# A change to a kernel

A Trainium2 kernel in raw Bass. Each change is traced through the code before it is run; then its result is given, and at the end why.

## The inputs

From the reference program:

~~~python
kernel_name = 'mk_gnn_ffn_d1_gnn_r64_27c195'
_drawn_inputs = setup_inputs
def setup_inputs(seed: int=0):
    np.random.seed(seed)
    _w = jnp.asarray
    def _rec_inputs():
        import jax
        import jax.numpy as jnp
        _gk = jax.random.key(seed)
        x = -0.0003713 + 1 * jax.random.normal(jax.random.fold_in(_gk, 1), (50000, 256), jnp.float32)
        src = jax.random.randint(jax.random.fold_in(_gk, 2), (25000,), 0, 50000, jnp.int32)
        dst = jax.random.randint(jax.random.fold_in(_gk, 3), (25000,), 0, 50000, jnp.int32)
        _o = jnp.argsort(dst, stable=True)
        src = src[_o]
        dst = dst[_o]
        edge_weight = 0.00107675 + 0.999702 * jax.random.normal(jax.random.fold_in(_gk, 12), (25000,), jnp.float32)
        return (x, src, dst, edge_weight)
    x, src, dst, edge_weight = _rec_inputs()
    def _L0_gnn_setup():
        import jax, jax.numpy as jnp
        import numpy as np
        N = 50000
        NNZ = 12500
        D = 256
        key = jax.random.key(seed)
        k1, k2, k3, k4 = jax.random.split(key, 4)
        m = jax.random.normal(k1, (N, D), dtype=jnp.float32)
        row = jnp.sort(jax.random.randint(k2, (NNZ,), 0, N))
        col = jax.random.randint(k3, (NNZ,), 0, N)
        vals = jax.random.normal(k4, (NNZ,), dtype=jnp.float32)
        return {'m': m, 'row': row, 'col': col, 'vals': vals}
    _L0_gnn_all = _L0_gnn_setup()
    _L0_gnn_in = {k: v for k, v in _L0_gnn_all.items() if k in ()}
    del _L0_gnn_all
    def _L0_ffn_setup():
        import math
        import jax, jax.numpy as jnp
        import numpy as np
        CAPACITY_FACTOR = 1.25
        key = jax.random.key(seed)
        ks = jax.random.split(key, 5)
        B, L, D, F, E = (8, 128, 256, 1024, 8)
        h = jax.random.normal(ks[0], (B, L, D), dtype=jnp.float32)
        gate_w = jax.random.normal(ks[1], (D, E), dtype=jnp.float32) * 0.02
        gate_b = jnp.zeros((E,), dtype=jnp.float32)
        w1 = jax.random.normal(ks[2], (E, D, F), dtype=jnp.float32) * (1.0 / math.sqrt(D))
        b1 = jnp.zeros((E, F), dtype=jnp.float32)
        w2 = jax.random.normal(ks[3], (E, F, D), dtype=jnp.float32) * (1.0 / math.sqrt(F))
        b2 = jnp.zeros((E, D), dtype=jnp.float32)
        return {'h': h, 'gate_w': gate_w, 'gate_b': gate_b, 'w1': w1, 'b1': b1, 'w2': w2, 'b2': b2}
    _L0_ffn_all = _L0_ffn_setup()
    _L0_ffn_in = {k: v for k, v in _L0_ffn_all.items() if k in ('gate_w', 'gate_b', 'w1', 'b1', 'w2', 'b2')}
    del _L0_ffn_all
    return {'x': x, 'src': src, 'dst': dst, 'edge_weight': edge_weight, 'L0_ffn_gate_w': _L0_ffn_in['gate_w'], 'L0_ffn_gate_b': _L0_ffn_in['gate_b'], 'L0_ffn_w1': _L0_ffn_in['w1'], 'L0_ffn_b1': _L0_ffn_in['b1'], 'L0_ffn_w2': _L0_ffn_in['w2'], 'L0_ffn_b2': _L0_ffn_in['b2']}
def setup_inputs(seed=0):
    import zlib
    import numpy as np
    out = dict(_drawn_inputs(seed))
    spreads = {'L0_ffn_gate_b': (0.0, 0.1), 'L0_ffn_b1': (0.0, 0.742), 'L0_ffn_b2': (0.0, 0.524)}
    factors = {}
    for name, (base, spread) in spreads.items():
        noise = np.random.default_rng([zlib.crc32(name.encode()), seed]).standard_normal(out[name].shape)
        drawn = base * np.exp(spread * noise) if base else spread * noise
        out[name] = jnp.asarray(drawn.astype(out[name].dtype))
    for name, factor in factors.items():
        out[name] = (out[name] * factor).astype(out[name].dtype)
    return out
~~~

## The kernel

This version passes the check below. Parts that the changes do not touch are left out, as marked.

~~~python
import math
from contextlib import ExitStack
import concourse.bass as bass
from concourse import mybir
ALU = mybir.AluOpType
ACT = mybir.ActivationFunctionType
AX = mybir.AxisListType
F32 = mybir.dt.float32
F32R = mybir.dt.float32r
F16 = mybir.dt.float16
I32 = mybir.dt.int32
U8 = mybir.dt.uint8
P = 128
G = 8
STEP = G * P
EPS = 1e-5
# ... lines 17 to 23 stand in the diff
    def inc(self):
        self.n += 1
        return 1
    def now(self):
        return self.base + self.n
HOLD = 6
INPUTS = 3
def steps(eng, total, unroll, body):
    for r in range(unroll):
        body(0, r)
    with eng.Fori(1, total // unroll) as i:
        for r in range(unroll):
            body(i, r)
    for r in range(total % unroll):
        body(total // unroll, r)
def edge_and_constants(nc, ctx, t):
    x, src, dst, weight = t["x"], t["src"], t["dst"], t["weight"]
    agg = t["agg"]
    N, D = x.shape
    M = src.shape[0]
    S = -(-M // STEP)
    LAST = S - 1
    REPEATED = S * STEP - M
    assert REPEATED < STEP and LAST % HOLD == 0
    def base_of(i, r):
        return M - STEP if (isinstance(i, int) and HOLD * i + r == LAST) else i * (HOLD * STEP) + r * STEP
    def sb(name, shape, dt):
        return ctx.enter_context(nc.sbuf_tensor(name, shape, dt))
    def sem(name):
        return ctx.enter_context(nc.semaphore(name))
# ... lines 54 to 63 left out
    earlier = sb("earlier", [P, 2, G, P], F16)
    stats = sb("e_stats", [P, G, 6], F32)
    mv = sb("e_mv", [P, 2, G, 2], F32)
    std = sb("e_std", [P, 2, G], F32)
    rstd = sb("e_rstd", [P, 2, G], F32)
    offset = sb("e_offset", [P, 2, G], F32)
# ... lines 70 to 74 left out
    shift = sb("shift", [P, G], F32)
    target = sb("target", [P, HOLD, G], I32)
    ones, before, ident, eps = t["ones"], t["before"], t["ident"], t["eps"]
    ps_sum = ctx.enter_context(nc.psum_tensor("ps_sum", [P, G, D], F32))
    ps_cnt = ctx.enter_context(nc.psum_tensor("ps_cnt", [P, 512], F32))
    weights_loaded = sem("weights_loaded")
    set_up = sem("set_up")
    pool_set = sem("pool_set")
# ... lines 83 to 87 left out
    stats_ready = sem("e_stats_ready")
    std_ready = sem("e_std_ready")
# ... lines 90 to 96 left out
    step = sem("e_step")
    BANKS = G * D // 512
    PER_BANK = G // BANKS
    AHEAD = HOLD - 1
    turn = lambda i, r: (HOLD // INPUTS) * i + r // INPUTS
# ... lines 102 to 105 left out
    with nc.Block() as block:
        @block.sync
        def _(sp):
            def load(i, r):
                s, h = HOLD * i + r, r % INPUTS
                if not (isinstance(i, int) and s < INPUTS):
                    sp.wait_ge(edge_done, s + 1 - INPUTS)
                b = base_of(i, r)
                sp.dma_start(dst_col[:, h, :], row_view(dst[bass.ds(b, STEP)])).then_inc(idx_loaded[h], 16)
                sp.dma_start(src_col[:, h, :], row_view(src[bass.ds(b, STEP)])).then_inc(idx_loaded[h], 16)
                sp.dma_start(w_col[:, h, :], row_view(weight[bass.ds(b, STEP)])).then_inc(idx_loaded[h], 16)
                sp.dma_start(src_row[:, h, :], src[bass.ds(b, STEP)].partition_broadcast(P))\
                    .then_inc(idx_loaded[h], 16)
            steps(sp, S, HOLD, load)
            w1, w2, raw = t["w1"], t["w2"], t["raw"]
            WF = raw.shape[1] // 2
# ... lines 122 to 195 left out
            def body(i, r):
                s, h, q = HOLD * i + r, r % 2, r % INPUTS
                zero(i)
                act.wait_ge(stats_ready, s + 1)
                act.activation(std[:, h, :], mv[:, h, :, 1], ACT.Sqrt, bias=eps[:, 0:1]).then_inc(std_ready, 1)
                zero(i)
                act.wait_ge(scale_ready, s + 1)
                if not (isinstance(i, int) and s < 2):
                    act.wait_ge(msg_ready, s - 1)
                for c in range(G):
                    last = act.activation(norm16[:, h, c, :], rows[:, q, c, :], ACT.Identity,
                                          bias=offset[:, h, c:c + 1], scale=rstd[:, h, c:c + 1])
                last.then_inc(norm_done, 1)
                if not (isinstance(i, int) and i == 0):
                    act.wait_ge(added[r], 16 * G * i)
                for b in range(BANKS):
                    zero(i)
                    act.wait_ge(summed, BANKS * s + b + 1)
                    part = slice(b * PER_BANK, (b + 1) * PER_BANK)
                    act.activation(sums[:, r, part, :], ps_sum[:, part, :], ACT.Copy).then_inc(sums_out, 1)
# ... lines 216 to 218 left out
        def _(v):
# ... lines 220 to 225 left out
            SET, PER = 1, 6
# ... lines 227 to 231 left out
            def body(i, r):
# ... lines 233 to 248 left out
                if isinstance(i, int) and s == LAST and REPEATED:
                    assert REPEATED % G == 0
                    v.wait_ge(step, n.now())
                    v.memset(w32[0:REPEATED // G, h, :], 0.0).then_inc(step, 1)
                    n.base += 1
                if not (isinstance(i, int) and s < 2):
                    v.wait_ge(summed, BANKS * (s - 1))
                masks(h, q, range(G // 2))
                v.wait_ge(std_ready, s + 1)
                v.reciprocal(rstd[:, h, :], std[:, h, :]).then_inc(step, n.inc())
                masks(h, q, range(G // 2, G // 2 + 1))
                v.wait_ge(step, n.now())
                v.scalar_tensor_tensor(out=offset[:, h, :], in0=mv[:, h, :, 0], scalar=-1.0, in1=rstd[:, h, :],
                                       op0=ALU.mult, op1=ALU.mult).then_inc(scale_ready, 1)
                masks(h, q, range(G // 2 + 1, G)).then_inc(step, n.inc())
                v.wait_ge(step, n.now())
                for c in range(G):
                    last = v.tensor_tensor(earlier[:, h, c, :],
                                           same[:, h, c, :].rearrange("j (p a) -> j a p", a=G)[:, c, :],
                                           before[:], ALU.mult)
                last.then_inc(masks_ready, 1)
                v.wait_ge(norm_done, s + 1)
                for c in range(G):
                    last = v.tensor_scalar(msg[:, h, c, :], norm16[:, h, c, :], w32[:, h, c:c + 1], None, ALU.mult)
                last.then_inc(msg_ready, 1)
                v.wait_ge(counted, s + 1)
                v.scalar_tensor_tensor(out=shift[:], in0=ps_cnt[:, 0:G], scalar=0.5, in1=shift[:],
                                       op0=ALU.is_gt, op1=ALU.mult).then_inc(step, n.inc())
                v.wait_ge(step, n.now())
                if not (isinstance(i, int) and i == 0):
                    v.wait_ge(added[r], 16 * G * i)
                v.tensor_tensor(target[:, r, :], shift[:], srcf[:, h, :], ALU.add).then_inc(edge_done, 1)
# ... lines 281 to 283 left out
        def _(pe):
            def body(i, r):
# ... lines 286 to 288 left out
                if not (isinstance(i, int) and s == 0):
                    pe.wait_ge(edge_done, s)
                for c in range(G):
                    for b in range(c):
                        pe.matmul(ps_cnt[:, c:c + 1], seen(b, c), ones[:, 0:1], start=(b == 0), stop=False)
                    last = pe.matmul(ps_cnt[:, c:c + 1], earlier[:, h, c, :], ones[:, 0:1],
                                     start=(c == 0), stop=True)
                last.then_inc(counted, 1)
                pe.wait_ge(msg_ready, s + 1)
                for k in range(BANKS):
                    if not (isinstance(i, int) and s == 0):
                        pe.wait_ge(sums_out, BANKS * (s - 1) + k + 1)
                    for c in range(k * PER_BANK, (k + 1) * PER_BANK):
                        for b in range(G):
                            last = pe.matmul(ps_sum[:, c, :], seen(b, c), msg[:, h, b, :],
                                             start=(b == 0), stop=(b == G - 1))
                    last.then_inc(summed, 1)
            steps(pe, S, HOLD, body)
def route_tokens(nc, ctx, t):
    x, agg, slots, out = t["x"], t["agg"], t["slots"], t["out"]
    gate_w, gate_b = t["gate_w"], t["gate_b"]
    N, D = x.shape
# ... lines 311 to 386 stand in the diff
    gated = sem("gated")
    hot_ready = sem("hot_ready")
    ranked = sem("ranked")
    slot_ready = sem("slot_ready")
# ... lines 391 to 399 stand in the diff
            sp.dma_start(gw[:], gate_w.rearrange("(k p) e -> p k e", p=P)).then_inc(consts, 16)
# ... lines 401 to 441 stand in the diff
            pool.affine_select(out=fresh[:], in_=fresh[:], compare_op=ALU.is_ge, fill=0.0, base=-REPEATED,
# ... lines 443 to 450 stand in the diff
                        out=slots[:, :], out_offset=bass.IndirectOffsetOnAxis(ap=slot_i[:, r, g:g + 1], axis=0),
                        in_=rec[:, r, g, :], in_offset=None, bounds_check=E * QUEUE - 1, oob_is_err=False,
                    ).then_inc(sent[r], 16)
            steps(pool, S, RING, body)
            for r in range(RING):
# ... lines 456 to 487 stand in the diff
                pe.wait_ge(hot_ready, s + 1)
# ... lines 489 to 495 stand in the diff
                              hot[:, q, g, :].unsqueeze(1).broadcast_to([P, G - 1 - g, E]),
                              start=False, stop=False, skip_group_check=True)
                for g in range(G):
# ... lines 499 to 668 stand in the diff
            v.scalar_tensor_tensor(out=halves[:], in0=halves[:], scalar=2.0, in1=count[:],
                                   op0=ALU.add, op1=ALU.subtract).then_inc(step, n.inc())
# ... lines 671 to 689 stand in the diff
            v.tensor_copy(half_unit[:], wholes[:])
# ... lines 691 to 698 stand in the diff
    first_unit, first_row, first_blank = t["first_unit"], t["first_row"], t["first_blank"]
    half_unit, half_row = t["half_unit"], t["half_row"]
    E, D, F = w1.shape
    N = out.shape[0]
    W = slots.shape[1]
    QUEUE, UNIT, UMAX = t["QUEUE"], t["UNIT"], t["UMAX"]
    KD, KF = D // P, F // P
    SUB = UNIT // P
    WF = KD * F
    assert KF * D == WF and E >= 6 and E % 2 == 0
    BLANK = UNIT + UNIT // 2
    HUGE = 1e4
    LEAD, KEEP = 2, 4
    def sb(name, shape, dt):
        return ctx.enter_context(nc.sbuf_tensor(name, shape, dt))
    def sem(name):
        return ctx.enter_context(nc.semaphore(name))
    raw, whi, wlo = t["raw"], t["whi"], t["wlo"]
# ... lines 717 to 719 left out
    b2b = sb("b2b", [P, E, D], F32)
    b2e = sb("b2e", [P, D], F32)
    rec = sb("u_rec", [P, SUB, W], F32)
    own = sb("own_rec", [P, 2, SUB, W], F32)
    x1 = sb("u_x1", [P, SUB, D], F32)
    keep = sb("keep", [P, KEEP, SUB, D], F32)
    blank = sb("blank", [P, BLANK // P, W], F32)
    token = sb("u_token", [P, SUB], I32)
# ... lines 728 to 740 left out
    ident = t["ident"]
    ps_T = ctx.enter_context(nc.psum_tensor("u_T", [P, KD, UNIT], F32))
    ps_H = ctx.enter_context(nc.psum_tensor("u_H", [P, 2, UNIT], F32))
    ps_Y = ctx.enter_context(nc.psum_tensor("u_Y", [P, SUB, 512], F32))
# ... lines 745 to 754 left out
    split = sem("split")
# ... lines 756 to 762 left out
    turned = sem("u_turned")
# ... lines 764 to 772 left out
    kept = sem("u_kept")
    step = sem("u_step")
# ... lines 775 to 795 left out
    with nc.Block() as block:
# ... lines 797 to 805 left out
            def load(u, row):
                sp.dma_start(rec[:], slots[bass.ds(row, UNIT), :].rearrange("(s p) w -> p s w", p=P))\
                    .then_inc(rec_loaded, 16)
# ... lines 809 to 850 left out
            pool.sem_inc(split, SEED["split"])
# ... lines 852 to 894 left out
            act.sem_inc(kept, SEED["kept"])
# ... lines 896 to 929 left out
        def _(v):
# ... lines 931 to 938 left out
            PER = 6
            def normalise(u):
                v.wait_ge(gathered, 16 * SUB * (u + 1))
                v.tensor_copy(own[:, u % 2], rec[:])
                if not isinstance(u, int):
                    v.wait_ge(turned, u)
                for s in range(SUB):
                    last = v.tensor_scalar(hn[:, s, :], x1[:, s, :], rec[:, s, MEAN:MEAN + 1],
                                           rec[:, s, RSTD:RSTD + 1], ALU.subtract, ALU.mult)
                last.then_inc(hn_ready, 1)
# ... lines 949 to 1037 left out
    N, D = x.shape
    E = gate_w.shape[1]
    C = max(1, math.ceil(CAPACITY_FACTOR * N / E))
    UNIT = 4 * P
    UMAX = -(-C // UNIT)
    QUEUE = (UMAX + 1) * UNIT
# ... lines 1044 to 1047 left out
    t["agg"] = nc.dram_tensor("agg", (AGG, D), F16, kind="Internal").ap()
    t["slots"] = nc.dram_tensor("slots", (E * QUEUE, W), F32, kind="Internal").ap()
    with ExitStack() as outer:
        t["ident"] = outer.enter_context(nc.sbuf_tensor("ident", [P, P], F32))
        t["before"] = outer.enter_context(nc.sbuf_tensor("before", [P, P], F16))
        t["ones"] = outer.enter_context(nc.sbuf_tensor("ones", [P, P], F16))
        t["eps"] = outer.enter_context(nc.sbuf_tensor("eps", [P, 1], F32))
# ... lines 1055 to 1058 left out
        t["raw"] = outer.enter_context(nc.sbuf_tensor("raw", [P, 2 * WF], F32))
        with ExitStack() as ctx:
            edge_and_constants(nc, ctx, t)
        t["whi"] = outer.enter_context(nc.sbuf_tensor("whi", [P, 2, 2 * WF], F32R))
        t["wlo"] = outer.enter_context(nc.sbuf_tensor("wlo", [P, 2, 2 * WF], F32R))
# ... lines 1064 to 1083 left out
~~~

## The check

Each version is built for the chip and then run in the instruction-level simulator with its race detector on. The run must end, and the outputs must be finite and agree with the reference within bounds. A version can fail by a data race, a semaphore race, a deadlock, NaN or inf, wrong values, a read of memory that it has not written, or a refusal by the build. The simulator fills memory that was never written with NaN and refuses most reads of bytes that still belong to an earlier tile.

## Change 1, to the kernel above

~~~diff
--- before.py
+++ after.py
@@ -17,7 +17,8 @@
 CAPACITY_FACTOR = 1.25
 FLAG = float(1 << 20)
 MEAN, RSTD, TOKEN, LOGIT = 0, 1, 2, 3
-RING = 4
+RING = 8
+AGGS = 4
 class Count:
     def __init__(self, base):
         self.base, self.n = base, 0
@@ -311,76 +312,82 @@
     E = gate_w.shape[1]
     KD = D // P
     W = slots.shape[1]
-    C, QUEUE = t["C"], t["QUEUE"]
+    C, QUEUE, UNIT, UMAX = t["C"], t["QUEUE"], t["UNIT"], t["UMAX"]
     S = -(-N // STEP)
     LAST = S - 1
     REPEATED = S * STEP - N
-    assert LAST % RING == 0
+    assert LAST % RING == 0 and RING % AGGS == 0 and S // RING >= 2
     def base_of(i, r):
         s = RING * i + r
         return N - STEP if (isinstance(i, int) and s == LAST) else i * (RING * STEP) + r * STEP
+    def before_of(i, r, back):
+        return (i, r - back) if r >= back else (i - 1, r - back + RING)
     def sb(name, shape, dt):
         return ctx.enter_context(nc.sbuf_tensor(name, shape, dt))
     def sem(name):
         return ctx.enter_context(nc.semaphore(name))
-    xt = sb("xt", [P, 2, G, D], F32)
-    at = sb("at", [P, 2, G, D], F16)
     x1 = sb("x1", [P, RING, G, D], F32)
+    at = sb("at", [P, AGGS, G, D], F16)
     rec = sb("rec", [P, RING, G, W], F32)
     h = sb("h", [P, 2, G, D], F32)
     hT = sb("hT", [P, G * KD, P], F32)
     gw = sb("gw", [P, KD, E], F32)
     gb = sb("gb", [P, E], F32)
+    ident16 = sb("ident16", [P, P], F16)
     stats = sb("t_stats", [P, G, 6], F32)
-    mv = sb("t_mv", [P, 2, G, 2], F32)
     std = sb("t_std", [P, 2, G], F32)
     shift = sb("t_shift", [P, 2, G], F32)
     token_i = sb("token_i", [P, G], I32)
-    token = sb("token", [P, G], F32)
+    token = sb("token", [P, 2, G], F32)
+    stride = sb("stride", [P, 1], F32)
+    repeat = sb("repeat", [P, 1], F32)
     expert_i = sb("expert_i", [P, E], I32)
     expert = sb("expert", [P, E], F32)
     prefer = sb("prefer", [P, E], F32)
-    limit = sb("limit", [P, E], F32)
     fresh = sb("fresh", [P, G], F16)
+    stale = sb("stale", [P, G], F32)
     upto = sb("upto", [P, P], F16)
-    lg = sb("lg", [P, G, E], F32)
     cand = sb("cand", [P, G, E], F32)
     top = sb("top", [P, G], F32)
-    best = sb("best", [P, G], F32)
+    best = sb("best", [P, 2, G], F32)
     hot = sb("hot", [P, 2, G, E], F16)
     place = sb("place", [P, 2, G + 1, E], F32)
-    kept_hot = sb("kept_hot", [P, G, E], F32)
     own = sb("own", [P, G, E], F32)
-    kept = sb("kept", [P, G], F32)
     where = sb("where", [P, G], F32)
+    full = sb("full", [P, G], F32)
     slot_i = sb("slot_i", [P, RING, G], I32)
     ones, before, ident, eps = t["ones"], t["before"], t["ident"], t["eps"]
-    ps_T = ctx.enter_context(nc.psum_tensor("ps_T", [P, G * KD, P], F32))
+    ps_A = ctx.enter_context(nc.psum_tensor("ps_A", [P, G, D], F32))
+    ps_T = ctx.enter_context(nc.psum_tensor("ps_T", [P, 2, 4, P], F32))
     ps_L = ctx.enter_context(nc.psum_tensor("ps_L", [P, 512], F32))
     ps_R = ctx.enter_context(nc.psum_tensor("ps_R", [P, 512], F32))
     logits = ps_L[:, 0:G * E].rearrange("p (g e) -> p g e", g=G)
     ranks = ps_R[:, 0:(G + 1) * E].rearrange("p (g e) -> p g e", g=G + 1)
-    bound_i = sb("bound_i", [1, E, t["UMAX"]], I32)
+    bound_i = sb("bound_i", [1, E, UMAX], I32)
     filled = sb("filled", [1, E], F32)
     queued = sb("queued", [1, E], F32)
-    over = sb("over", [1, E, t["UMAX"]], F32)
+    over = sb("over", [1, E, UMAX], F32)
+    beyond = sb("beyond", [1, E, UMAX], F32)
     count = sb("count", [1, E], F32)
+    wholes = sb("wholes", [1, E], F32)
+    halves = sb("halves", [1, E], F32)
     begin = sb("begin", [1, E + 1], F32)
     offset = sb("offset", [1, E], F32)
-    beyond = sb("beyond", [1, E, t["UMAX"]], F32)
-    wholes = sb("wholes", [1, E], F32)
-    halves = sb("halves", [1, E], F32)
     half_at = sb("half_at", [1, E], F32)
     first_unit, first_row, first_blank = t["first_unit"], t["first_row"], t["first_blank"]
     half_unit, half_row = t["half_unit"], t["half_row"]
     consts = sem("t_consts")
     split = sem("t_split")
     pool_set = sem("t_pool_set")
-    loaded = [sem(f"t_loaded{r}") for r in range(2)]
+    vector_set = sem("t_vector_set")
+    x_loaded = [sem(f"x_loaded{r}") for r in range(RING)]
+    agg_loaded = [sem(f"agg_loaded{r}") for r in range(AGGS)]
+    agg_up = sem("agg_up")
     x1_ready = sem("x1_ready")
     stats_ready = sem("t_stats_ready")
     std_ready = sem("t_std_ready")
     norm_ready = sem("norm_ready")
+    token_next = sem("token_next")
     h_ready = sem("h_ready")
     turned = sem("turned")
     hT_ready = sem("hT_ready")
@@ -391,9 +398,12 @@
     out_written = [sem(f"out_written{r}") for r in range(RING)]
     sent = [sem(f"sent{r}") for r in range(RING)]
     step = sem("t_step")
-    step_b = sem("t_step_b")
+    scaled = sem("t_scaled")
+    chosen = sem("t_chosen")
+    placed = sem("t_placed")
     BANKS = G * KD * P // 512
     PER_BANK = G * KD // BANKS
+    LEAD = 3
     with nc.Block() as block:
         @block.sync
         def _(sp):
@@ -401,41 +411,41 @@
             sp.dma_start(gb[:], gate_b.partition_broadcast(P)).then_inc(consts, 16)
             def load(i, r):
                 s = RING * i + r
-                if not (isinstance(i, int) and s < 2):
-                    sp.wait_ge(x1_ready, s - 1)
                 b = base_of(i, r)
-                sp.dma_start(xt[:, r % 2], x[bass.ds(b, STEP), :].rearrange("(p g) d -> p g d", g=G))\
-                    .then_inc(loaded[r % 2], 16)
-                sp.dma_start(at[:, r % 2], agg[bass.ds(b, STEP), :].rearrange("(p g) d -> p g d", g=G))\
-                    .then_inc(loaded[r % 2], 16)
-            def store(i, r, b):
+                if not (isinstance(i, int) and s < AGGS):
+                    sp.wait_ge(agg_up, s + 1 - AGGS)
+                    sp.nop(nofuse=True)
+                sp.dma_start(at[:, r % AGGS], agg[bass.ds(b, STEP), :].rearrange("(p g) d -> p g d", g=G))\
+                    .then_inc(agg_loaded[r % AGGS], 16)
+                if not (isinstance(i, int) and i == 0):
+                    sp.wait_ge(out_written[r], 16 * i)
+                    sp.nop(nofuse=True)
+                    sp.wait_ge(h_ready, BANKS * (s + 1 - RING))
+                    sp.nop(nofuse=True)
+                sp.dma_start(x1[:, r], x[bass.ds(b, STEP), :].rearrange("(p g) d -> p g d", g=G))\
+                    .then_inc(x_loaded[r], 16)
+            def store(i, r):
                 sp.wait_ge(x1_ready, RING * i + r + 1)
-                sp.dma_start(out[bass.ds(b, STEP), :].rearrange("(p g) d -> p g d", g=G), x1[:, r])\
+                sp.nop(nofuse=True)
+                sp.dma_start(out[bass.ds(base_of(i, r), STEP), :].rearrange("(p g) d -> p g d", g=G), x1[:, r])\
                     .then_inc(out_written[r], 16)
-            load(0, 0)
-            for r in range(1, RING):
-                load(0, r)
-                store(0, r - 1, base_of(0, r - 1))
-            with sp.Fori(1, S // RING) as i:
-                for r in range(RING):
-                    load(i, r)
-                    if r:
-                        store(i, r - 1, base_of(i, r - 1))
-                    else:
-                        store(i - 1, RING - 1, base_of(i - 1, RING - 1))
+            def body(i, r):
+                if not (isinstance(i, int) and RING * i + r < LEAD):
+                    store(*before_of(i, r, LEAD))
+                load(i, r)
+            steps(sp, S, RING, body)
             n = S // RING
-            load(n, 0)
-            store(n - 1, RING - 1, base_of(n - 1, RING - 1))
+            for back in range(LEAD - 1, 0, -1):
+                store(*before_of(n, 0, back))
             sp.wait_ge(out_written[RING - 1], 16 * n)
-            store(n, 0, base_of(n, 0))
+            store(n, 0)
             for r in range(RING):
                 sp.wait_ge(out_written[r], 16 * (n + (r == 0)))
         @block.gpsimd
         def _(pool):
             pool.iota(token_i[:], [[1, G]], base=0, channel_multiplier=G).then_inc(pool_set, 1)
             pool.iota(expert_i[:], [[1, E]], base=0, channel_multiplier=0).then_inc(pool_set, 1)
-            pool.iota(bound_i[:], [[0, E], [t["UNIT"], t["UMAX"]]], base=0, channel_multiplier=0)\
-                .then_inc(pool_set, 1)
+            pool.iota(bound_i[:], [[0, E], [UNIT, UMAX]], base=0, channel_multiplier=0).then_inc(pool_set, 1)
             pool.memset(fresh[:], 1.0).then_inc(pool_set, 1)
             pool.memset(upto[:], 1.0).then_inc(pool_set, 1)
             pool.wait_ge(pool_set, 5)
@@ -443,8 +453,14 @@
                                pattern=[[1, G]], channel_multiplier=G).then_inc(pool_set, 1)
             pool.affine_select(out=upto[:], in_=upto[:], compare_op=ALU.is_ge, fill=0.0, base=0,
                                pattern=[[1, P]], channel_multiplier=-1).then_inc(pool_set, 1)
+            raw, whi, wlo = t["raw"], t["whi"], t["wlo"]
+            pool.tensor_copy(whi[:, 0, :], raw[:]).then_inc(split, 1)
+            pool.wait_ge(split, 1)
+            pool.tensor_tensor(wlo[:, 0, :], raw[:], whi[:, 0, :].bitcast(F32), ALU.subtract).then_inc(split, 1)
             def body(i, r):
-                pool.wait_ge(slot_ready, RING * i + r + 1)
+                s = RING * i + r
+                pool.wait_ge(slot_ready, s + 1)
+                pool.wait_ge(token_next, s + 1)
                 pool.nop(nofuse=True)
                 for g in range(G):
                     pool.indirect_dma_start(
@@ -456,32 +472,65 @@
                 pool.wait_ge(sent[r], 16 * G * (S // RING + (r < S % RING)))
         @block.scalar
         def _(act):
+            act.wait_ge(vector_set, 1)
+            def deviation(i, r):
+                s = RING * i + r
+                act.wait_ge(stats_ready, s + 1)
+                act.activation(std[:, r % 2, :], rec[:, r, :, RSTD], ACT.Sqrt, bias=eps[:, 0:1])\
+                    .then_inc(std_ready, 1)
+            def number(i, r):
+                s = RING * i + r
+                q = r % 2
+                last_step = isinstance(i, int) and s == LAST
+                if not (isinstance(i, int) and i == 0):
+                    act.wait_ge(sent[r], 16 * G * i)
+                if not (isinstance(i, int) and s == 0):
+                    act.wait_ge(token_next, s)
+                act.activation(rec[:, r, :, TOKEN].bitcast(I32), token[:, q, :], ACT.Identity,
+                               bias=repeat[:, 0:1] if last_step else 0.0)
+                act.activation(token[:, 1 - q, :], token[:, q, :], ACT.Identity, bias=stride[:, 0:1])\
+                    .then_inc(token_next, 1)
             def body(i, r):
                 s = RING * i + r
                 q = r % 2
-                act.wait_ge(stats_ready, s + 1)
-                act.activation(std[:, q, :], mv[:, q, :, 1], ACT.Sqrt, bias=eps[:, 0:1]).then_inc(std_ready, 1)
+                number(i, r)
                 act.wait_ge(norm_ready, s + 1)
                 if not (isinstance(i, int) and s < 2):
                     act.wait_ge(turned, BANKS * (s - 1))
                 act.nop(nofuse=True)
+                def normalise(k):
+                    for g in range(k * G // BANKS, (k + 1) * G // BANKS):
+                        last = act.activation(h[:, q, g, :], x1[:, r, g, :], ACT.Identity,
+                                              bias=shift[:, q, g:g + 1], scale=rec[:, r, g, RSTD:RSTD + 1])
+                    last.then_inc(h_ready, 1)
                 def copy(k):
                     if k == 0 and not (isinstance(i, int) and s < 1):
                         act.wait_ge(gated, s)
                     act.wait_ge(turned, BANKS * s + k + 1)
                     part = slice(k * PER_BANK, (k + 1) * PER_BANK)
-                    act.activation(hT[:, part, :], ps_T[:, part, :], ACT.Copy).then_inc(hT_ready, 1)
-                for k in range(BANKS):
-                    for g in range(k * G // BANKS, (k + 1) * G // BANKS):
-                        last = act.activation(h[:, q, g, :], x1[:, r, g, :], ACT.Identity,
-                                              bias=shift[:, q, g:g + 1], scale=rec[:, r, g, RSTD:RSTD + 1])
-                    last.then_inc(h_ready, 1)
-                    if k:
-                        copy(k - 1)
-                copy(BANKS - 1)
+                    act.activation(hT[:, part, :], ps_T[:, k % 2], ACT.Copy).then_inc(hT_ready, 1)
+                normalise(0)
+                normalise(1)
+                copy(0)
+                normalise(2)
+                copy(1)
+                if not (isinstance(i, int) and s == LAST):
+                    deviation(*((i, r + 1) if r + 1 < RING else (i + 1, 0)))
+                normalise(3)
+                copy(2)
+                copy(3)
+            deviation(0, 0)
             steps(act, S, RING, body)
         @block.tensor
         def _(pe):
+            def aggregate(i, r):
+                s = RING * i + r
+                pe.wait_ge(agg_loaded[r % AGGS], 16 * ((RING // AGGS) * i + r // AGGS + 1))
+                if not (isinstance(i, int) and s == 0):
+                    pe.wait_ge(x1_ready, s)
+                for g in range(G):
+                    last = pe.matmul(ps_A[:, g, :], ident16[:], at[:, r % AGGS, g, :], start=True, stop=True)
+                last.then_inc(agg_up, 1)
             def rank(i, r):
                 s = RING * i + r
                 q = r % 2
@@ -489,7 +538,8 @@
                 if not (isinstance(i, int) and s < 1):
                     pe.wait_ge(slot_ready, s)
                 for g in range(G):
-                    pe.matmul(ranks[:, 0:g + 1, :], before[:], hot[:, q, g, :].unsqueeze(1).broadcast_to([P, g + 1, E]),
+                    pe.matmul(ranks[:, 0:g + 1, :], before[:],
+                              hot[:, q, g, :].unsqueeze(1).broadcast_to([P, g + 1, E]),
                               start=(g == 0), stop=False, skip_group_check=True)
                 for g in range(G - 1):
                     pe.matmul(ranks[:, g + 1:G, :], upto[:],
@@ -499,170 +549,173 @@
                     last = pe.matmul(ranks[:, G, :], ones[:], hot[:, q, g, :],
                                      start=False, stop=(g == G - 1), skip_group_check=True)
                 last.then_inc(ranked, 1)
-            def gate(s, k, i):
+            def gate(i, r, k):
+                s = RING * i + r
+                q = r % 2
                 pe.wait_ge(hT_ready, BANKS * s + k + 1)
-                if not (isinstance(i, int) and isinstance(s, int) and s < 1):
-                    pe.wait_ge(hot_ready, s)
-                else:
-                    pe.wait_ge(consts, 32)
+                if k == 0:
+                    if not (isinstance(i, int) and s < 1):
+                        pe.wait_ge(hot_ready, s)
+                    pe.matmul(logits, ident[:], gb[:].unsqueeze(1).broadcast_to([P, G, E]),
+                              start=True, stop=False, skip_group_check=True)
                 for g in range(k * G // BANKS, (k + 1) * G // BANKS):
                     for kd in range(KD):
                         last = pe.matmul(logits[:, g, :], hT[:, g * KD + kd, :], gw[:, kd, :],
-                                         start=(kd == 0), stop=(kd == KD - 1))
+                                         start=False, stop=(kd == KD - 1), skip_group_check=True)
                 if k == BANKS - 1:
                     last.then_inc(gated, 1)
+            def turn(i, r, k):
+                s = RING * i + r
+                q = r % 2
+                pe.wait_ge(h_ready, BANKS * s + k + 1)
+                if not (isinstance(i, int) and s < 1 and k < 2):
+                    pe.wait_ge(hT_ready, BANKS * s + k - 1)
+                for n in range(PER_BANK):
+                    g, kd = divmod(k * PER_BANK + n, KD)
+                    last = pe.transpose(ps_T[:, k % 2, n, :], h[:, q, g, kd * P:(kd + 1) * P], ident[:])
+                last.then_inc(turned, 1)
             def body(i, r):
                 s = RING * i + r
-                q = r % 2
-                for k in range(BANKS):
-                    pe.wait_ge(h_ready, BANKS * s + k + 1)
-                    if not (isinstance(i, int) and s < 1):
-                        pe.wait_ge(hT_ready, BANKS * (s - 1) + k + 1)
-                    for n in range(k * PER_BANK, (k + 1) * PER_BANK):
-                        g, kd = divmod(n, KD)
-                        last = pe.transpose(ps_T[:, n, :], h[:, q, g, kd * P:(kd + 1) * P], ident[:])
-                    last.then_inc(turned, 1)
-                    if k == 1 and not (isinstance(i, int) and s < 1):
-                        rank(*((i, r - 1) if r else (i - 1, RING - 1)))
-                    if k:
-                        gate(s, k - 1, i)
-                gate(s, BANKS - 1, i)
+                if not (isinstance(i, int) and s == LAST):
+                    aggregate(*((i, r + 1) if r + 1 < RING else (i + 1, 0)))
+                turn(i, r, 0)
+                turn(i, r, 1)
+                gate(i, r, 0)
+                turn(i, r, 2)
+                gate(i, r, 1)
+                turn(i, r, 3)
+                gate(i, r, 2)
+                if not (isinstance(i, int) and s == 0):
+                    rank(*before_of(i, r, 1))
+                gate(i, r, 3)
+            pe.wait_ge(vector_set, 1)
+            pe.wait_ge(consts, 32)
+            aggregate(0, 0)
             steps(pe, S, RING, body)
-            rank(LAST // RING, 0)
+            rank(S // RING, 0)
         @block.vector
         def _(v):
+            v.tensor_copy(ident16[:], ident[:])
+            v.memset(stride[:], float(STEP))
+            v.memset(repeat[:], -float(REPEATED))
+            v.memset(place[:, 1, G, :], 0.0)
             v.wait_ge(pool_set, 7)
-            v.tensor_copy(token[:], token_i[:])
+            v.tensor_scalar(stale[:], fresh[:], -FLAG, FLAG, ALU.mult, ALU.add)
             v.tensor_copy(expert[:], expert_i[:]).then_inc(step, 1)
             v.wait_ge(step, 1)
-            v.tensor_scalar(prefer[:], expert[:], -1.0, float(E), ALU.mult, ALU.add)
-            v.tensor_scalar(limit[:], expert[:], float(QUEUE), float(C), ALU.mult, ALU.add)
-            v.tensor_scalar(place[:, 1, G, :], expert[:], float(QUEUE), None, ALU.mult).then_inc(step, 1)
+            v.tensor_scalar(prefer[:], expert[:], -1.0, float(E), ALU.mult, ALU.add).then_inc(step, 1)
             v.wait_ge(step, 2)
-            v.wait_ge(consts, 32)
-            SET, PER_A, PER_B, CHOICE = 2, 4, 12, 6
-            def steps_before(i, r, back):
-                return (i, r - back) if r >= back else (i - 1, r - back + RING)
-            def statistics(i, r, n):
-                s = RING * i + r
-                q = r % 2
-                last_step = isinstance(i, int) and s == LAST
-                v.wait_ge(loaded[q], 32 * ((RING // 2) * i + r // 2 + 1))
-                if not (isinstance(i, int) and i == 0):
-                    v.wait_ge(sent[r], 16 * G * i)
-                    v.wait_ge(out_written[r], 16 * i)
-                v.tensor_tensor(x1[:, r], xt[:, q], at[:, q], ALU.add).then_inc(x1_ready, 1)
-                if not (isinstance(i, int) and s < 2):
-                    slot(*steps_before(i, r, 2), Count((s - 2) * PER_B + CHOICE))
+            v.tensor_copy(token[:, 0, :], token_i[:]).then_inc(vector_set, 1)
+            SET = 2
+            def add(i, r):
+                s = RING * i + r
+                v.wait_ge(agg_up, s + 1)
+                v.wait_ge(x_loaded[r], 16 * (i + 1))
+                v.tensor_tensor(x1[:, r], ps_A[:], x1[:, r], ALU.add).then_inc(x1_ready, 1)
+            def statistics(i, r):
+                s = RING * i + r
                 v.wait_ge(x1_ready, s + 1)
                 for g in range(G):
                     last = v.bn_stats(stats[:, g, :], x1[:, r, g, :])
-                last.then_inc(step, n.inc())
-                if last_step:
-                    v.tensor_scalar(token[:], token[:], -float(REPEATED), None, ALU.add).then_inc(step, n.inc())
-                else:
-                    v.engine_nop().then_inc(step, n.inc())
-                v.wait_ge(step, n.now())
+                last.then_inc(step, 1)
+                if not (isinstance(i, int) and i == 0):
+                    v.wait_ge(sent[r], 16 * G * i)
+                v.wait_ge(step, s + (1 + SET))
                 v.nop(nofuse=True)
                 for g in range(G):
-                    last = v.bn_aggr(mv[:, q, g, :], stats[:, g, :])
+                    last = v.bn_aggr(rec[:, r, g, MEAN:RSTD + 1], stats[:, g, :])
                 last.then_inc(stats_ready, 1)
-            def scales(i, r, n):
+            def scales(i, r):
                 s = RING * i + r
                 q = r % 2
-                v.tensor_copy(rec[:, r, :, TOKEN].bitcast(I32), token[:]).then_inc(step, n.inc())
-                v.wait_ge(step, n.now())
-                v.tensor_scalar(token[:], token[:], float(STEP), None, ALU.add)
-                v.tensor_copy(rec[:, r, :, MEAN], mv[:, q, :, 0])
                 v.wait_ge(std_ready, s + 1)
-                v.reciprocal(rec[:, r, :, RSTD], std[:, q, :]).then_inc(step, n.inc())
-                v.wait_ge(step, n.now())
-                v.scalar_tensor_tensor(out=shift[:, q, :], in0=mv[:, q, :, 0], scalar=-1.0,
-                                       in1=rec[:, r, :, RSTD], op0=ALU.mult, op1=ALU.mult)\
-                    .then_inc(norm_ready, 1)
-                assert n.n == PER_A, n.n
-            def choice(i, r, n):
+                v.reciprocal(rec[:, r, :, RSTD], std[:, q, :]).then_inc(scaled, 1)
+                v.wait_ge(scaled, s + 1)
+                if not (isinstance(i, int) and s < 2):
+                    v.wait_ge(h_ready, BANKS * (s - 1))
+                v.scalar_tensor_tensor(out=shift[:, q, :], in0=rec[:, r, :, MEAN], scalar=-1.0,
+                                       in1=rec[:, r, :, RSTD], op0=ALU.mult, op1=ALU.mult).then_inc(norm_ready, 1)
+            def choice(i, r):
                 s = RING * i + r
                 q = r % 2
+                n = Count(s * 4)
                 last_step = isinstance(i, int) and s == LAST
                 v.wait_ge(gated, s + 1)
-                v.tensor_tensor(lg[:], logits, gb[:].unsqueeze(1).broadcast_to([P, G, E]), ALU.add)\
-                    .then_inc(step_b, n.inc())
-                v.wait_ge(step_b, n.now())
-                v.tensor_reduce(top[:], lg[:], AX.X, ALU.max).then_inc(step_b, n.inc())
-                v.wait_ge(step_b, n.now())
+                v.tensor_reduce(top[:], logits, AX.X, ALU.max).then_inc(chosen, n.inc())
+                v.wait_ge(chosen, n.now())
                 less = rec[:, r, :, LOGIT:LOGIT + E]
-                v.tensor_tensor(less, lg[:], top[:].unsqueeze(2).broadcast_to([P, G, E]), ALU.subtract)\
-                    .then_inc(step_b, n.inc())
-                v.wait_ge(step_b, n.now())
+                v.tensor_tensor(less, logits, top[:].unsqueeze(2).broadcast_to([P, G, E]), ALU.subtract)\
+                    .then_inc(chosen, n.inc())
+                v.wait_ge(chosen, n.now())
                 v.scalar_tensor_tensor(out=cand[:], in0=less, scalar=0.0,
                                        in1=prefer[:].unsqueeze(1).broadcast_to([P, G, E]),
-                                       op0=ALU.is_equal, op1=ALU.mult).then_inc(step_b, n.inc())
-                v.wait_ge(step_b, n.now())
-                v.tensor_reduce(best[:], cand[:], AX.X, ALU.max).then_inc(step_b, n.inc())
-                v.wait_ge(step_b, n.now())
+                                       op0=ALU.is_equal, op1=ALU.mult).then_inc(chosen, n.inc())
+                v.wait_ge(chosen, n.now())
+                v.tensor_reduce(best[:, q, :], cand[:], AX.X, ALU.max).then_inc(chosen, n.inc())
+                v.wait_ge(chosen, n.now())
+                assert n.n == 4
+                first = own[:] if last_step else hot[:, q]
+                pick = v.tensor_tensor(first, cand[:], best[:, q, :].unsqueeze(2).broadcast_to([P, G, E]), ALU.is_equal)
                 if last_step:
-                    v.tensor_tensor(own[:], cand[:], best[:].unsqueeze(2).broadcast_to([P, G, E]), ALU.is_equal)\
-                        .then_inc(step_b, n.inc())
-                    v.wait_ge(step_b, n.now())
-                    v.tensor_tensor(hot[:, q], own[:], fresh[:].unsqueeze(2).broadcast_to([P, G, E]), ALU.mult)\
-                        .then_inc(hot_ready, 1)
-                else:
-                    v.tensor_tensor(hot[:, q], cand[:], best[:].unsqueeze(2).broadcast_to([P, G, E]), ALU.is_equal)\
-                        .then_inc(hot_ready, 1)
-                    v.engine_nop().then_inc(step_b, n.inc())
-            def slot(i, r, n):
+                    pick.then_inc(chosen, 1)
+                    v.wait_ge(chosen, n.now() + 1)
+                    pick = v.tensor_tensor(hot[:, q], own[:], fresh[:].unsqueeze(2).broadcast_to([P, G, E]), ALU.mult)
+                pick.then_inc(hot_ready, 1)
+            def slot(i, r):
                 s = RING * i + r
                 q = r % 2
+                n = Count(s * 4)
+                last_step = isinstance(i, int) and s == LAST
                 v.wait_ge(ranked, s + 1)
                 v.wait_ge(hot_ready, s + 1)
-                v.tensor_tensor(place[:, q], ranks, place[:, 1 - q, G, :].unsqueeze(1).broadcast_to([P, G + 1, E]),
-                                ALU.add).then_inc(step_b, n.inc())
-                v.wait_ge(step_b, n.now())
-                v.tensor_tensor(kept_hot[:], place[:, q, 0:G, :], limit[:].unsqueeze(1).broadcast_to([P, G, E]),
-                                ALU.is_lt)
-                v.tensor_tensor(own[:], place[:, q, 0:G, :], hot[:, q], ALU.mult).then_inc(step_b, n.inc())
-                v.wait_ge(step_b, n.now())
-                v.tensor_tensor(kept_hot[:], kept_hot[:], hot[:, q], ALU.mult).then_inc(step_b, n.inc())
-                v.tensor_reduce(where[:], own[:], AX.X, ALU.add).then_inc(step_b, n.inc())
-                v.wait_ge(step_b, n.now())
-                v.tensor_reduce(kept[:], kept_hot[:], AX.X, ALU.add).then_inc(step_b, n.inc())
-                v.wait_ge(step_b, n.now())
-                v.scalar_tensor_tensor(out=where[:], in0=kept[:], scalar=-FLAG, in1=where[:],
-                                       op0=ALU.mult, op1=ALU.add).then_inc(step_b, n.inc())
-                v.wait_ge(step_b, n.now())
-                v.tensor_scalar(slot_i[:, r, :], where[:], FLAG, None, ALU.add).then_inc(slot_ready, 1)
-                assert n.n == PER_B - CHOICE, n.n
+                v.tensor_tensor(place[:, q], ranks,
+                                place[:, 1 - q, G, :].unsqueeze(1).broadcast_to([P, G + 1, E]),
+                                ALU.add).then_inc(placed, n.inc())
+                v.wait_ge(placed, n.now())
+                v.tensor_tensor(own[:], place[:, q, 0:G, :], hot[:, q], ALU.mult).then_inc(placed, n.inc())
+                v.wait_ge(placed, n.now())
+                v.tensor_reduce(where[:], own[:], AX.X, ALU.add).then_inc(placed, n.inc())
+                v.wait_ge(placed, n.now())
+                v.tensor_scalar(full[:], where[:], float(C), FLAG, ALU.is_ge, ALU.mult)
+                v.scalar_tensor_tensor(out=where[:], in0=best[:, q, :], scalar=-float(QUEUE), in1=where[:],
+                                       op0=ALU.mult, op1=ALU.add).then_inc(placed, n.inc())
+                v.wait_ge(placed, n.now())
+                assert n.n == 4
+                if last_step:
+                    v.tensor_tensor(full[:], full[:], stale[:], ALU.add).then_inc(placed, 1)
+                    v.wait_ge(placed, n.now() + 1)
+                v.scalar_tensor_tensor(out=slot_i[:, r, :], in0=where[:], scalar=float(E * QUEUE), in1=full[:],
+                                       op0=ALU.add, op1=ALU.add).then_inc(slot_ready, 1)
             def body(i, r):
                 s = RING * i + r
-                a = Count(s * PER_A + SET)
-                statistics(i, r, a)
-                scales(i, r, a)
+                add(i, r)
+                statistics(i, r)
+                if not (isinstance(i, int) and s < 2):
+                    slot(*before_of(i, r, 2))
+                scales(i, r)
                 if not (isinstance(i, int) and s == 0):
-                    choice(*steps_before(i, r, 1), Count((s - 1) * PER_B))
+                    choice(*before_of(i, r, 1))
             steps(v, S, RING, body)
-            n = LAST // RING
-            slot(*steps_before(n, 0, 1), Count((LAST - 1) * PER_B + CHOICE))
-            choice(n, 0, Count(LAST * PER_B))
-            slot(n, 0, Count(LAST * PER_B + CHOICE))
-            raw, whi, wlo = t["raw"], t["whi"], t["wlo"]
-            v.tensor_copy(whi[:, 0, :], raw[:]).then_inc(split, 1)
-            n = Count(S * PER_A + SET)
+            n = S // RING
+            slot(*before_of(n, 0, 1))
+            choice(n, 0)
+            slot(n, 0)
+            n = Count(S + SET)
             v.wait_ge(slot_ready, S)
-            v.tensor_tensor(filled[:], place[0:1, LAST % 2, G, :], limit[0:1, :], ALU.min).then_inc(step, n.inc())
+            v.tensor_scalar(queued[:], place[0:1, LAST % 2, G, :], float(C), None, ALU.min).then_inc(step, n.inc())
             v.wait_ge(step, n.now())
-            v.scalar_tensor_tensor(out=queued[:], in0=expert[0:1, :], scalar=-float(QUEUE), in1=filled[:],
-                                   op0=ALU.mult, op1=ALU.add).then_inc(step, n.inc())
-            v.wait_ge(step, n.now())
-            v.tensor_tensor(over[:], queued[:].unsqueeze(2).broadcast_to([1, E, t["UMAX"]]), bound_i[:], ALU.is_gt)\
+            v.scalar_tensor_tensor(out=filled[:], in0=expert[0:1, :], scalar=float(QUEUE), in1=queued[:],
+                                   op0=ALU.mult, op1=ALU.add)
+            v.tensor_tensor(over[:], queued[:].unsqueeze(2).broadcast_to([1, E, UMAX]), bound_i[:], ALU.is_gt)\
                 .then_inc(step, n.inc())
             v.wait_ge(step, n.now())
             v.tensor_reduce(count[:], over[:], AX.X, ALU.add).then_inc(step, n.inc())
-            v.tensor_scalar(queued[:], queued[:], -float(t["UNIT"] // 2), None, ALU.add).then_inc(step, n.inc())
+            v.tensor_scalar(queued[:], queued[:], -float(UNIT // 2), None, ALU.add).then_inc(step, n.inc())
             v.wait_ge(step, n.now())
-            v.tensor_tensor(beyond[:], queued[:].unsqueeze(2).broadcast_to([1, E, t["UMAX"]]), bound_i[:], ALU.is_gt)\
+            v.tensor_tensor(beyond[:], queued[:].unsqueeze(2).broadcast_to([1, E, UMAX]), bound_i[:], ALU.is_gt)\
                 .then_inc(step, n.inc())
             v.tensor_scalar(wholes[:], count[:], -1.0, 1.0, ALU.add, ALU.max).then_inc(step, n.inc())
+            v.memset(begin[:], 0.0)
             v.wait_ge(step, n.now())
             v.tensor_reduce(halves[:], beyond[:], AX.X, ALU.add).then_inc(step, n.inc())
             v.wait_ge(step, n.now())
@@ -671,19 +724,18 @@
             v.wait_ge(step, n.now())
             v.scalar_tensor_tensor(out=count[:], in0=halves[:], scalar=1.0, in1=wholes[:],
                                    op0=ALU.max, op1=ALU.add).then_inc(step, n.inc())
-            v.memset(begin[:], 0.0).then_inc(step, n.inc())
             v.wait_ge(step, n.now())
             for e in range(E):
-                v.scalar_tensor_tensor(out=begin[:, e + 1:e + 2], in0=count[:, e:e + 1], scalar=1.0,
-                                       in1=begin[:, e:e + 1], op0=ALU.max, op1=ALU.add).then_inc(step, n.inc())
+                v.tensor_tensor(begin[:, e + 1:e + 2], count[:, e:e + 1], begin[:, e:e + 1], ALU.add)\
+                    .then_inc(step, n.inc())
                 v.wait_ge(step, n.now())
             v.tensor_tensor(wholes[:], wholes[:], begin[:, 0:E], ALU.add).then_inc(step, n.inc())
             v.tensor_scalar(offset[:], expert[0:1, :], float(QUEUE), None, ALU.mult).then_inc(step, n.inc())
             v.wait_ge(step, n.now())
-            v.scalar_tensor_tensor(out=offset[:], in0=begin[:, 0:E], scalar=-float(t["UNIT"]), in1=offset[:],
+            v.scalar_tensor_tensor(out=offset[:], in0=begin[:, 0:E], scalar=-float(UNIT), in1=offset[:],
                                    op0=ALU.mult, op1=ALU.add).then_inc(step, n.inc())
             v.wait_ge(step, n.now())
-            v.scalar_tensor_tensor(out=half_at[:], in0=wholes[:], scalar=float(t["UNIT"] // 2), in1=offset[:],
+            v.scalar_tensor_tensor(out=half_at[:], in0=wholes[:], scalar=float(UNIT // 2), in1=offset[:],
                                    op0=ALU.mult, op1=ALU.add).then_inc(step, n.inc())
             v.wait_ge(step, n.now())
             v.tensor_copy(first_unit[:], begin[:])
@@ -691,8 +743,6 @@
             v.tensor_copy(half_row[:], half_at[:])
             v.tensor_copy(first_row[:], offset[:])
             v.tensor_copy(first_blank[:], filled[:]).then_inc(step, n.inc())
-            v.wait_ge(split, 1)
-            v.tensor_tensor(wlo[:, 0, :], raw[:], whi[:, 0, :].bitcast(F32), ALU.subtract)
 def run_experts(nc, ctx, t):
     slots, out = t["slots"], t["out"]
     w1, b1, w2, b2 = t["w1"], t["b1"], t["w2"], t["b2"]
~~~

### Trace

1. Hunks in order.
- `RING` 4 to 8; new `AGGS = 4`.
- SBUF: `xt`, `mv`, `lg`, `limit`, `kept*` go; `x1`, `rec`, `slot_i` get 8 slots, `at` 4; new `ident16`, `stride`, `repeat`, `stale`, `full`; `token` and `best` get 2 slots. PSUM: new `ps_A`, smaller `ps_T`. New semaphores `vector_set`, `x_loaded`, `agg_loaded`, `agg_up`, `token_next`.
- `step_b` becomes `scaled`, `chosen`, `placed`; `LEAD = 3`.
- SP: x loads straight into `x1`; stores run LEAD steps behind.
- Pool: takes the `whi`/`wlo` split; the scatter also waits on `token_next`.
- ACT: new `deviation` and `number`; `copy` reads `ps_T[:, k % 2]`.
- PE: new `aggregate`; the bias enters `logits` by matmul; `turn` alternates two banks.
- DVE: new set-up, `add`, `bn_aggr` into `rec`, new `slot` arithmetic, reworked tail; `v.memset(begin[:], 0.0)` moves up and loses its increment.

2. Numbers. N = 50000, STEP = 1024, S = 49, LAST = 48, REPEATED = 176, S // RING = 6. The assert holds: 48 % 8 = 0, 8 % 4 = 0, 6 >= 2. BANKS = 4, PER_BANK = 4. PSUM: `ps_A` 8 KiB = 4 banks, `ps_T` 2 banks, `ps_L` 1, `ps_R` 1, exactly 8 of 8. Each `ps_A[:, g, :]` is 1 KiB, inside one bank.

3. SBUF per partition. KD = 2 and F = 1024 give WF = 2048. `raw` is 16 KiB; `whi` and `wlo` are 32 KiB each; 80 KiB together. Route phase: `x1` 8×8×256×4 = 64 KiB, `at` 16, `h` 16, `hT` 8, so 104 KiB, where the old set (`xt` 16, `at` 8, `x1` 32, `h`, `hT`) was 80. W is set in omitted lines; if it is near LOGIT + E = 11, `rec` is about 3 KiB. Small tensors add about 5 KiB. The sum is near 192 KiB against about 208 usable (the Trainium skill, SBUF — State Buffer). Outer tensors in lines 1055-1058 and 1064 onward are omitted.

4. SP order. Body s issues store(s-3), then load(s), so stores 0 to 45 come from the loop (s = 3 to 48). The tail loop `range(LEAD - 1, 0, -1)` gives back = 2, 1, hence steps 46 and 47, then `store(n, 0)` = 48. All 49 blocks are stored. Is the `at` slot free? `sp.wait_ge(agg_up, s + 1 - AGGS)` at s = 4 needs aggregate(0) complete, which closes it. Is `x1[:, r]` free at s = 8? `out_written[0] >= 16` covers store 0, and `h_ready >= 4` covers normalise of step 0, which itself follows `bn_stats` through `step`, `stats_ready`, `std_ready`, `norm_ready`. Deadlock test: load(s) precedes store(s-2), which needs only add(s-2), whose loads were issued earlier. No cycle.

5. Overlapping stores. Step 48 starts at row 48976. Step 47 covers 48128 to 49151 and step 46 ends at 48127. Only step 47 overlaps, and `sp.wait_ge(out_written[RING - 1], 16 * n)` = 96 is its sixth store on slot 7.

6. `ps_A`. aggregate(s) waits `x1_ready >= s`, so add(s-1) has finished reading; add(s) waits `agg_up >= s + 1`. `agg_loaded` at s = 12 (i = 1, r = 4): 16×(2 + 1 + 1) = 64, the fourth load on slot 0 (steps 0, 4, 8, 12). The counts agree. PE order is aggregate(s+1) before turn(s); of PE's work add(s) needs only aggregate(s), issued a body earlier.

7. `ps_T` and `hT`. turn(s, k) waits `hT_ready >= 4s + k - 1`, the copy two places back, which read the same bank k % 2. copy(k) waits `turned >= 4s + k + 1`; k = 0 waits `gated >= s`, which frees `hT`. ACT body s holds deviation(s+1), which needs `stats_ready >= s + 2`. DVE reaches statistics(s+1) after choice(s-1) and add(s+1). aggregate(s+1) opens PE body s, so this resolves. slot(s-1) needs rank(s-1), which follows gate(s, 2) and so copy(2) of step s, which follows deviation(s+1); that in turn needs only statistics(s+1), placed before slot(s-1). The chain is acyclic.

8. `logits`. The bias matmul with `start=True` covers all 64 columns; the later ones add with `start=False`. It waits `hot_ready >= s`, which follows both DVE reads of `logits` through `chosen`. `gb` is covered by `consts >= 32` on PE.

9. `rec` and `std`. `bn_aggr` writes MEAN and variance into `rec[:, r, g, 0:2]` after `sent[r] >= 128 i`. deviation reads the variance; the reciprocal overwrites it after `std_ready`. `std[:, q]` for s+1 is rewritten after `stats_ready >= s + 2`; the reciprocal of s-1 was closed by `scaled`. `number` writes TOKEN and then increments `token_next` on the next instruction; the Trainium skill (PSUM — Partial Sum Buffer) states that the ScalarE queue is strict FIFO. Step 48 tokens are 49152 − 176 + local = 48976 + local, matching the rows.

10. Slot values. `best` = E − e, so where − best·QUEUE + E·QUEUE = position + e·QUEUE. Stale rows have `hot` = 0 and `stale` = FLAG, so they land out of bounds and are dropped. `best[:, q]` is next written in choice(s+2), DVE body s+3, after slot(s) in body s+2 and its `placed` wait. `full` and `where` are written by two neighbours, with the increment on the second; `where` is read by the first and overwritten by the second. Counts: `chosen` and `placed` give 4 per step, and `step` = 2 + 49 = `Count(S + SET)`.

11. Pool split. `tensor_copy` into F32R and `tensor_tensor` are SBUF only, joined by `pool.wait_ge(split, 1)`. Whether GpSimd may write float32r, the Trainium skill does not say.

12. `begin`. Before the change: `v.memset(begin[:], 0.0).then_inc(step, n.inc())`, then a wait. Now the memset follows the `wholes` instruction and carries no increment, so the next `v.wait_ge(step, n.now())` does not cover it. Does a later wait? The following `tensor_reduce(halves...)` increments `step` and is waited on, as are two more instructions, before `begin[:, 0:1]` is read at e = 0. The memset is earlier in the same FIFO, and several DVE operations with waits intervene. The same holds for `filled`, followed by an incrementing neighbour. The dropped `max(count, 1.0)` is harmless: `wholes >= 1` and `max(halves, 1) >= 1`.

13. Set-up writes. `ident16`, `stride`, `repeat`, `place[:, 1, G, :]` and `stale` precede the instructions that raise `step` and `vector_set`; ACT and PE wait on `vector_set`. `stale` reads `fresh` after `pool_set >= 7`.

14. `shift[:, q]` waits `h_ready >= 4(s − 1)`, the end of normalise(s-2). `slot_i[:, r]` is rewritten in slot(s), after `sent[r]` was waited on in statistics(s). `less` is covered by that wait too.

15. Weighing. No certain fault appears. The open risks, in order: SBUF space with omitted tensors, the float32r write on GpSimd, and the ACT activation with an I32 output. The riskiest new access is the x load into `x1[:, r]`, closed by `sp.wait_ge(out_written[r], 16 * i)` and `sp.wait_ge(h_ready, BANKS * (s + 1 - RING))`. The forecast is a pass.

Verdict before the run: it passes the check (chance of passing: 62 in 100).

### Result

The version passed the check. It also gave the right result on a Trainium2 chip.

## Why change 1 passed

A near version failed with a data race:

~~~text
PsumBankConflict: PSUM bank conflict (core 0): PE WRITE(ps_L) and the earlier DVE READ(ps_L) both use PSUM bank 6, partitions 0-31, and nothing orders them: the earlier instruction is DVE instruction #1253 and engine PE is only synchronized with DVE instructions through #1251.
Prior Instruction I-7027 : DVE TensorTensor wait:S[t_chosen]>=1 out=[dt.float32@rec_set+3:[[704, 128], [11, 8], [1, 8]]] in=[dt.float32@ps_L_set:[[512, 128], [1, 64]], dt.float32@top_set:[[8, 128], [1, 8], [0, 8]]] op=AluOpType.subtract  update:S[t_chosen]++1
[cut]
~~~

From that version to this one (the hunks that bear on the fault; one other is left out):

~~~diff
--- before.py
+++ after.py
@@ -362,6 +362,6 @@
     ps_L = ctx.enter_context(nc.psum_tensor("ps_L", [P, 512], F32))
     ps_R = ctx.enter_context(nc.psum_tensor("ps_R", [P, 512], F32))
-    logits = ps_L[:, 0:2 * G * E].rearrange("p (b g e) -> p b g e", b=2, g=G)
-    ranks = ps_R[:, 0:2 * (G + 1) * E].rearrange("p (b g e) -> p b g e", b=2, g=G + 1)
+    logits = ps_L[:, 0:G * E].rearrange("p (g e) -> p g e", g=G)
+    ranks = ps_R[:, 0:(G + 1) * E].rearrange("p (g e) -> p g e", g=G + 1)
     bound_i = sb("bound_i", [1, E, UMAX], I32)
     filled = sb("filled", [1, E], F32)
@@ -536,16 +536,16 @@
                 q = r % 2
                 pe.wait_ge(hot_ready, s + 1)
-                if not (isinstance(i, int) and s < 2):
-                    pe.wait_ge(slot_ready, s - 1)
+                if not (isinstance(i, int) and s < 1):
+                    pe.wait_ge(slot_ready, s)
                 for g in range(G):
-                    pe.matmul(ranks[:, q, 0:g + 1, :], before[:],
+                    pe.matmul(ranks[:, 0:g + 1, :], before[:],
                               hot[:, q, g, :].unsqueeze(1).broadcast_to([P, g + 1, E]),
                               start=(g == 0), stop=False, skip_group_check=True)
                 for g in range(G - 1):
-                    pe.matmul(ranks[:, q, g + 1:G, :], upto[:],
+                    pe.matmul(ranks[:, g + 1:G, :], upto[:],
                               hot[:, q, g, :].unsqueeze(1).broadcast_to([P, G - 1 - g, E]),
                               start=False, stop=False, skip_group_check=True)
                 for g in range(G):
-                    last = pe.matmul(ranks[:, q, G, :], ones[:], hot[:, q, g, :],
+                    last = pe.matmul(ranks[:, G, :], ones[:], hot[:, q, g, :],
                                      start=False, stop=(g == G - 1), skip_group_check=True)
                 last.then_inc(ranked, 1)
@@ -555,11 +555,11 @@
                 pe.wait_ge(hT_ready, BANKS * s + k + 1)
                 if k == 0:
-                    if not (isinstance(i, int) and s < 2):
-                        pe.wait_ge(hot_ready, s - 1)
-                    pe.matmul(logits[:, q], ident[:], gb[:].unsqueeze(1).broadcast_to([P, G, E]),
+                    if not (isinstance(i, int) and s < 1):
+                        pe.wait_ge(hot_ready, s)
+                    pe.matmul(logits, ident[:], gb[:].unsqueeze(1).broadcast_to([P, G, E]),
                               start=True, stop=False, skip_group_check=True)
                 for g in range(k * G // BANKS, (k + 1) * G // BANKS):
                     for kd in range(KD):
-                        last = pe.matmul(logits[:, q, g, :], hT[:, g * KD + kd, :], gw[:, kd, :],
+                        last = pe.matmul(logits[:, g, :], hT[:, g * KD + kd, :], gw[:, kd, :],
                                          start=False, stop=(kd == KD - 1), skip_group_check=True)
                 if k == BANKS - 1:
@@ -642,8 +642,8 @@
                 last_step = isinstance(i, int) and s == LAST
                 v.wait_ge(gated, s + 1)
-                v.tensor_reduce(top[:], logits[:, q], AX.X, ALU.max).then_inc(chosen, n.inc())
+                v.tensor_reduce(top[:], logits, AX.X, ALU.max).then_inc(chosen, n.inc())
                 v.wait_ge(chosen, n.now())
                 less = rec[:, r, :, LOGIT:LOGIT + E]
-                v.tensor_tensor(less, logits[:, q], top[:].unsqueeze(2).broadcast_to([P, G, E]), ALU.subtract)\
+                v.tensor_tensor(less, logits, top[:].unsqueeze(2).broadcast_to([P, G, E]), ALU.subtract)\
                     .then_inc(chosen, n.inc())
                 v.wait_ge(chosen, n.now())
~~~

The most fragile place was PSUM bank 6, `ps_L`, which TensorE writes and VectorE reads every step. The deciding rule is in the Trainium skill (PSUM — Partial Sum Buffer): two engines must be kept apart by bank × quadrant, even at different columns. The message applies the same rule.

The near version split `logits` into two halves by `q`. That is 2×8×8 = 128 fp32 columns, all inside the one 512-column bank. It relaxed the gate to `pe.wait_ge(hot_ready, s - 1)` and skipped it for `s < 2`. The bias matmul of step 1 therefore had no wait on `choice` of step 0. The DVE instruction in the message, I-7027, is that step's subtract into `less`: it waits `t_chosen>=1`, writes `rec_set+3` (LOGIT = 3) and reads 64 columns of `ps_L`. The PE write is cut from the message; it is likely step 1's bias matmul.

Here `pe.wait_ge(hot_ready, s)` applies from s = 1. `hot_ready` is raised by `pick`, which follows both reads of `logits` through the `chosen` waits, so the bank is free before `start=True` writes it. The kernel before the change had the same wait in `gate`. `ranks` in `ps_R` is guarded alike by `pe.wait_ge(slot_ready, s)`. The near version relaxed that wait too; a conflict there is not run.

The trace in hindsight. One count in step 10 is inexact: `chosen` and `placed` give 4 per step only up to step 47; in step 48 the `last_step` branches add a fifth increment to each, which no later count uses. Step 8 decided it: the bias matmul waits `hot_ready >= s`, after both DVE reads of `logits`. The trace named the `x1` load the riskiest new access and did not test the `ps_R` guard `pe.wait_ge(slot_ready, s)`.

Step 3 rested on left-out lines for W and the outer tensors. The message's strides 704 and 11 give W = 11, so `rec` is 2816 bytes. Step 11 was left open. Step 12 rested on queue order for increments on a later instruction.

The pass and the chip run settle SBUF space, the float32r write on GpSimd, the I32 activation output, and the `begin` and `filled` writes.

To carry over. When a change double-buffers or moves a PSUM region that one engine writes and another reads, work out which 2 KiB bank each half lies in. Halves in one bank and quadrant need the writer ordered against the immediately preceding step's reads, not only against those two steps back.
